# A change to a kernel

A Trainium2 kernel in raw Bass. Each change is traced through the code before it is run; then its result is given, and at the end why.

## The inputs

From the reference program:

~~~python
kernel_name = 'mk_dlrm_tower_d1_rec_r8_a581c6'
~~~

The reference program's inputs, by name, type and shape:

~~~text
r_dense_features: float32 [2048, 128]
ids: int32 [2048, 26]
tbl_0: float32 [1250, 128]
tbl_1: float32 [125000, 128]
tbl_2: float32 [12500, 128]
tbl_3: float32 [1250, 128]
tbl_4: float32 [1000, 128]
tbl_5: float32 [1250, 128]
tbl_6: float32 [1250, 128]
tbl_7: float32 [12500, 128]
tbl_8: float32 [1250, 128]
tbl_9: float32 [1000, 128]
tbl_10: float32 [1250, 128]
tbl_11: float32 [1000, 128]
tbl_12: float32 [1000, 128]
tbl_13: float32 [12500, 128]
tbl_14: float32 [1000, 128]
tbl_15: float32 [1250, 128]
tbl_16: float32 [1250, 128]
tbl_17: float32 [12500, 128]
tbl_18: float32 [12500, 128]
tbl_19: float32 [1250, 128]
tbl_20: float32 [1000, 128]
tbl_21: float32 [1000, 128]
tbl_22: float32 [1250, 128]
tbl_23: float32 [12500, 128]
tbl_24: float32 [12500, 128]
tbl_25: float32 [1000, 128]
W_top1: float32 [607, 512]
b_top1: float32 [512]
W_top2: float32 [512, 256]
b_top2: float32 [256]
W_top3: float32 [256, 1]
~~~

## The kernel

This version passes the check below. Parts that the changes do not touch are left out, as marked.

~~~python
from contextlib import ExitStack
import concourse.bass as bass
from concourse import mybir
BATCH, DIM = 2048, 128
ROWS = (1250, 125000, 12500, 1250, 1000, 1250, 1250, 12500, 1250, 1000, 1250, 1000, 1000, 12500, 1000, 1250,
        1250, 12500, 12500, 1250, 1000, 1000, 1250, 12500, 12500, 1000)
FIELDS = len(ROWS)
SHORT, LONG = 1000, 1250
LONGS = [f for f in range(FIELDS) if ROWS[f] == LONG][:1]
ONE_HOT = [f for f in range(FIELDS) if ROWS[f] == SHORT] + LONGS
GATHERED = [f for f in range(FIELDS) if f not in ONE_HOT]
PART_ROWS = 125
EVEN_ROWS = PART_ROWS // 16 * 16
VECTORS = FIELDS + 1
DENSE = VECTORS - 1
PAIRS = VECTORS * (VECTORS - 1) // 2
DELTAS = VECTORS // 2
TILE = 128
TILES = 2
CHUNK = TILES * TILE
CHUNKS = BATCH // CHUNK
ALL_TILES = CHUNKS * TILES
BANK = 512
QUADS = 4
COUPLE = 2
PRODUCT = COUPLE * VECTORS
HALF_ARRAY = 64
PRODUCT_ROWS = HALF_ARRAY + PRODUCT
CHUNK_GROUPS = CHUNK // QUADS
STEP_GROUPS = 8
TILE_STEPS = TILE // QUADS // STEP_GROUPS
CHUNK_STEPS = TILES * TILE_STEPS
BATCH_SIZES = (4, 4, 3, 3, 3)
TILE_ROWS = len(GATHERED)
TILE_BATCHES = len(BATCH_SIZES)
assert sum(BATCH_SIZES) == TILE_ROWS
CHUNK_BATCHES = TILES * TILE_BATCHES
RING = TILES * TILE_ROWS
TILE_SLOTS = 3
PAIR = BANK // CHUNK
HOT = len(ONE_HOT)
HOT_PAIRS = -(-HOT // PAIR)
WIDTHS = [min(PAIR, HOT - PAIR * j) for j in range(HOT_PAIRS)]
PARTS = [ROWS[ONE_HOT[PAIR * j]] // PART_ROWS for j in range(HOT_PAIRS)]
FIRST_PART = [sum(WIDTHS[n] * PARTS[n] for n in range(j)) for j in range(HOT_PAIRS + 1)]
FIRST_MASK = [sum(PARTS[:j]) for j in range(HOT_PAIRS + 1)]
MASKS = FIRST_MASK[-1]
MASK_RING = 8
ID_RING = 5
BANKS = 4
KINDS = [ROWS[SHORT_] // PART_ROWS for SHORT_ in (ONE_HOT[0], ONE_HOT[-1])]
HIDDEN1, HIDDEN2 = 512, 256
PAIR_TILES = 3
PAIR_ROWS = PAIRS // PAIR_TILES
KTILES = PAIR_TILES + 1
MTILES1, MTILES2 = HIDDEN1 // 128, HIDDEN2 // 128
HALVES = 2
STRIP = 32
HALF = CHUNK // HALVES
HALF_GROUPS = CHUNK_GROUPS // HALVES
Y_ROWS = STRIP + 1
WRAP = VECTORS + DELTAS - 1
SLOT = QUADS * CHUNK_GROUPS
SLOTS = VECTORS * WRAP + (VECTORS + 1) * (VECTORS - 1) + 1
FIRST_SLOT = VECTORS * (WRAP - DELTAS)
SCRATCH_DMAS = 2 * QUADS
def tile_batch(b):
    first = sum(BATCH_SIZES[:b])
    return range(first, first + BATCH_SIZES[b])
# ... lines 70 to 72 left out
def part_of(h, k):
    j, m = divmod(h, PAIR)
    return FIRST_PART[j] + m * PARTS[j] + k
def build(nc, dense, ids, ids_of_field, tables, w1, b1, w2, b2, w3, out):
    fp32, fp32r, int32 = mybir.dt.float32, mybir.dt.float32r, mybir.dt.int32
    ALU, ACT = mybir.AluOpType, mybir.ActivationFunctionType
    scratch = [nc.dram_tensor(f"scratch{n}", (SLOTS, QUADS, CHUNK_GROUPS), fp32, kind="Internal").ap()
               for n in range(2)]
    with ExitStack() as ctx:
        def sb(name, shape, dt=fp32):
            return ctx.enter_context(nc.sbuf_tensor(name, shape, dt))
        def ps(name, shape):
            return ctx.enter_context(nc.psum_tensor(name, shape, fp32))
        def sem(name):
            return ctx.enter_context(nc.semaphore(name))
# ... lines 88 to 92 left out
        high = sb("high", [PART_ROWS, FIRST_PART[-1], DIM], fp32r)
        low = sb("low", [PART_ROWS, FIRST_PART[-1], DIM], fp32r)
# ... lines 95 to 97 left out
        dense_sb = sb("dense_sb", [DIM, 2, CHUNK])
        features = sb("features", [128, KTILES, CHUNK])
        w1_sb = sb("w1_sb", [128, KTILES, HIDDEN1])
        w2_sb = sb("w2_sb", [128, MTILES1, HIDDEN2])
        w3_sb = sb("w3_sb", [128, MTILES2])
        b1_sb = sb("b1_sb", [128, MTILES1])
        b2_sb = sb("b2_sb", [128, MTILES2])
        hidden1 = sb("hidden1", [128, MTILES1, CHUNK])
        hidden2 = sb("hidden2", [128, MTILES2, CHUNK])
# ... lines 107 to 112 left out
        def stage(h):
            for place, hs in spare:
                if h in hs:
                    at = sum(PARTS[before // PAIR] for before in hs[:hs.index(h)]) * DIM
                    return place[:, at:at + PARTS[h // PAIR] * DIM].rearrange("p (k d) -> p k d", d=DIM)
        moved = ps("moved", [128, BANK])
        banks = ps("banks", [128, BANKS, BANK])
        mlp = ps("mlp", [128, 2, BANK])
        row_of = ps("row_of", [128, BANK])
        ids_loaded = [sem(f"ids_loaded{n}") for n in range(2)]
        hot_ids_loaded = [sem(f"hot_ids_loaded{n}") for n in range(ID_RING)]
        dense_loaded = [sem(f"dense_loaded{n}") for n in range(2)]
        table_loaded = [sem(f"table_loaded{n}") for n in range(HOT)]
        weights_loaded = sem("weights_loaded")
        constants_made = sem("constants_made")
        rows_loaded = [sem(f"rows_loaded{b}") for b in range(CHUNK_BATCHES)]
        rows_numbered = sem("rows_numbered")
        high_made = sem("high_made")
        low_made = sem("low_made")
        weights_summed = sem("weights_summed")
        mask_made = sem("mask_made")
        mask_used = sem("mask_used")
        pair_kept = sem("pair_kept")
        dense_placed = sem("dense_placed")
        dense_kept = sem("dense_kept")
        batch_ready = sem("batch_ready")
        batch_kept = sem("batch_kept")
        step_ready = sem("step_ready")
        step_kept = sem("step_kept")
        scratch_written = sem("scratch_written")
        pairs_loaded = sem("pairs_loaded")
        first_ready = sem("first_ready")
        first_kept = sem("first_kept")
        second_ready = sem("second_ready")
        second_kept = sem("second_kept")
        y_ready = sem("y_ready")
        y_kept = sem("y_kept")
        out_written = sem("out_written")
        WEIGHTS = 7
        CONSTANTS = 4
# ... lines 153 to 156 left out
            whole = vectors[:, first:first + 1, v:v + 1]
            return bass.AP(whole.tensor, whole.offset,
                           [list(whole.ap[0]), [1, count], [(second - first) * VECTORS, TILES], [VECTORS, TILE]])
        def write_quad(engine, c, q):
            couple, s = divmod(q, COUPLE)
            block_row, block_column = HALF_ARRAY * couple + VECTORS * s, VECTORS * (COUPLE - 1 - s)
            for rows_, columns, slot in (
                ((0, VECTORS - 1), (0, VECTORS - 1), VECTORS * (WRAP - VECTORS + 1)),
                ((DELTAS + 1, VECTORS), (VECTORS - DELTAS, VECTORS), (VECTORS + 1) * (DELTAS + 1)),
            ):
                height, width = rows_[1] - rows_[0], columns[1] - columns[0]
                into = bass.AP(scratch[c % 2].tensor, slot * SLOT + q * CHUNK_GROUPS,
                               [[(VECTORS + 1) * SLOT, height], [VECTORS * SLOT, width], [1, CHUNK_GROUPS]])
                engine.dma_start(into, products[block_row + rows_[0]:block_row + rows_[1],
                                                block_column + columns[0]:block_column + columns[1], :])\
                    .then_inc(scratch_written, 16)
        def second_of(c, m):
            return mlp[:, m, 0:CHUNK] if c < CHUNKS - 2 else banks[:, m, 0:CHUNK]
        def result_of(c):
            return mlp[:, 0, 0:HALF] if c < CHUNKS - 2 else banks[:, MTILES2, 0:HALF]
        block = ctx.enter_context(nc.Block())
        @block.sync
        def _(sp):
# ... lines 180 to 189 left out
            def load_hot_ids(c, j):
                n = c * HOT_PAIRS + j
                if c >= CHUNKS:
                    return
                if n >= ID_RING:
                    c_, j_ = divmod(n - ID_RING, HOT_PAIRS)
                    sp.wait_ge(mask_made, c_ * MASKS + FIRST_MASK[j_ + 1])
                first, size = j * PAIR * CHUNK, WIDTHS[j] * CHUNK
                sp.dma_start(hot_ids[:, n % ID_RING, 0:size],
                             ids_of_field[c:c + 1, first:first + size].broadcast_to([128, size])).then_inc(hot_ids_loaded[n % ID_RING], 16)
# ... lines 200 to 205 left out
            def write_products(c):
                sp.wait_ge(step_kept, (c + 1) * CHUNK_STEPS)
                if c >= 2:
                    sp.wait_ge(pairs_loaded, 16 * (c - 1))
                for q in range(QUADS if c < CHUNKS - 1 else QUADS - 1):
                    write_quad(sp, c, q)
            def load_pairs(c):
                sp.wait_ge(scratch_written, 16 * SCRATCH_DMAS * (c + 1))
                if c:
                    sp.wait_ge(first_ready, MTILES1 * c)
                sp.dma_start(features[0:PAIR_ROWS, 0:PAIR_TILES, :],
                             scratch[c % 2][FIRST_SLOT:FIRST_SLOT + PAIRS, :, :]
                             .rearrange("(k p) q g -> p k (q g)", p=PAIR_ROWS)).then_inc(pairs_loaded, 16)
            def store_y(c):
                if c < 0:
                    return
                sp.wait_ge(y_kept, c + 1)
                for half in range(HALVES):
                    first = c * CHUNK + half * HALF
                    sp.dma_start(out[first:first + HALF, :].rearrange("b o -> o b"),
                                 hidden2[half * STRIP:half * STRIP + 1, 1, 0:HALF]).then_inc(out_written, 16)
            load_ids(0, slice(0, TILES))
            load_hot_ids(0, 0)
            load_table(0)
            load_table(1)
# ... lines 231 to 257 left out
            def chunk(i):
                write_products(i - 1)
                load_pairs(i - 1)
                load_hot_ids(i + 1, 0)
                load_hot_ids(i + 1, 1)
                load_dense(i + 1)
                store_y(i - 2)
                load_hot_ids(i + 1, 2)
                load_hot_ids(i + 1, 3)
                load_hot_ids(i + 1, 4)
            for i in range(1, CHUNKS):
                chunk(i)
            write_products(CHUNKS - 1)
            load_pairs(CHUNKS - 1)
            store_y(CHUNKS - 2)
            store_y(CHUNKS - 1)
            sp.wait_ge(out_written, 16 * HALVES * CHUNKS)
        @block.gpsimd
        def _(pool):
# ... lines 277 to 303 left out
        def _(pe):
            def turn(t, b):
                if t >= ALL_TILES:
                    return
                n = t * TILE_BATCHES + b
                batch = tile_batch(b)
                pe.wait_ge(rows_loaded[t % TILES * TILE_BATCHES + b], (t // TILES + 1) * 16 * len(batch))
                if n:
                    pe.wait_ge(batch_kept, n)
                for m, v in enumerate(batch):
                    last = nc.tensor.transpose(moved[:, m * TILE:(m + 1) * TILE],
                                               rows[:, (t * TILE_ROWS + v) % RING, :], identity[:, :])
                last.then_inc(batch_ready, 1)
# ... lines 317 to 353 left out
            def first_layer(c, m):
                if c < 0:
                    return
                if m == 0:
                    pe.wait_ge(pairs_loaded, 16 * (c + 1))
                    pe.wait_ge(dense_kept, c + 1)
                    if c == 0:
                        pe.wait_ge(weights_summed, 1)
                    elif c < CHUNKS - 1:
                        pe.wait_ge(second_kept, MTILES2 * c)
                        pe.wait_ge(y_kept, c)
                if m >= 2:
                    pe.wait_ge(first_kept, MTILES1 * c + m - 1)
                for k in range(KTILES):
                    height = PAIR_ROWS if k < PAIR_TILES else DIM
# ... lines 369 to 371 left out
            def second_layer(c, m):
                if c < 0:
                    return
                if m == 0:
                    pe.wait_ge(first_kept, MTILES1 * (c + 1))
                for k in range(MTILES1):
                    last = nc.tensor.matmul(second_of(c, m), w2_sb[:, k, m * 128:(m + 1) * 128], hidden1[:, k, :],
                                            start=(k == 0), stop=(k == MTILES1 - 1))
                last.then_inc(second_ready, 1)
            def second_layer_at_once(c):
                if c == CHUNKS - 2:
                    pe.wait_ge(step_kept, CHUNKS * CHUNK_STEPS)
                else:
                    pe.wait_ge(second_kept, MTILES2 * c)
                for k in range(MTILES1):
                    pe.wait_ge(first_kept, MTILES1 * c + k + 1)
                    for m in range(MTILES2):
                        last = nc.tensor.matmul(second_of(c, m), w2_sb[:, k, m * 128:(m + 1) * 128],
                                                hidden1[:, k, :], start=(k == 0), stop=(k == MTILES1 - 1))
                        if k == MTILES1 - 1:
                            last.then_inc(second_ready, 1)
            def last_layer(c):
                if c < 0:
                    return
                if c == CHUNKS - 1:
                    pe.wait_ge(y_kept, c)
                for m in range(MTILES2):
                    pe.wait_ge(second_kept, MTILES2 * c + m + 1)
                    for half in range(HALVES):
                        groups = slice(half * HALF_GROUPS, (half + 1) * HALF_GROUPS)
                        to = half * STRIP
                        last = nc.tensor.matmul(result_of(c)[to:to + 1, :], w3_sb[:, m:m + 1],
                                                hidden2[:, m, :].rearrange("d (q g) -> d q g", q=QUADS)[:, :, groups],
                                                start=(m == 0), stop=(m == MTILES2 - 1),
                                                tile_position=(0, to))
                last.then_inc(y_ready, 1)
            def first_chunk():
                look_up(0, 0)
                turn(0, 0)
# ... lines 411 to 422 left out
                multiply(0, 1)
                turn(1, 3)
                multiply(0, 2)
                turn(1, 4)
                multiply(0, 3)
                multiply(0, 4)
                turn(2, 0)
                multiply(0, 5)
                multiply(0, 6)
                turn(2, 1)
                multiply(0, 7)
            def chunk(i):
                a_now, b_now, a_next = TILES * i, TILES * i + 1, TILES * (i + 1)
                c = i - 1 if i < CHUNKS - 1 else -1
                look_up(i, 0)
                turn(a_now, 2)
                last_layer(i - 2)
                look_up(i, 1)
                turn(a_now, 3)
                look_up(i, 2)
                turn(a_now, 4)
                look_up(i, 3)
                turn(b_now, 0)
                look_up(i, 4)
                turn(b_now, 1)
                first_layer(c, 0)
                multiply(i, 0)
                turn(b_now, 2)
                first_layer(c, 1)
                multiply(i, 1)
                turn(b_now, 3)
                first_layer(c, 2)
                multiply(i, 2)
                turn(b_now, 4)
                first_layer(c, 3)
                multiply(i, 3)
                multiply(i, 4)
                turn(a_next, 0)
                multiply(i, 5)
                second_layer(c, 0)
                multiply(i, 6)
                turn(a_next, 1)
                second_layer(c, 1)
                multiply(i, 7)
            pe.wait_ge(constants_made, CONSTANTS)
            first_chunk()
            for i in range(1, CHUNKS):
                chunk(i)
            for c in (CHUNKS - 2, CHUNKS - 1):
                for m in range(MTILES1):
                    first_layer(c, m)
                second_layer_at_once(c)
                last_layer(c)
        @block.vector
        def _(dve):
            def split(h):
                dve.wait_ge(high_made, h + 1)
                p = slice(part_of(h, 0), part_of(h, PARTS[h // PAIR]))
                nc.vector.tensor_tensor(low[:, p, :], stage(h)[0:PART_ROWS, :, :], high[:, p, :].bitcast(fp32),
                                        ALU.subtract).then_inc(low_made, 1)
            def make_masks(c, j):
                n = c * HOT_PAIRS + j
                dve.wait_ge(hot_ids_loaded[n % ID_RING], 16 * (n // ID_RING + 1))
                for k in range(PARTS[j]):
                    mask = c * MASKS + FIRST_MASK[j] + k
                    if mask >= MASK_RING:
                        dve.wait_ge(mask_used, mask + 1 - MASK_RING)
                    row = sum(KINDS[:KINDS.index(PARTS[j])]) + k
                    size = WIDTHS[j] * CHUNK
                    nc.vector.tensor_tensor(masks[:, mask % MASK_RING, 0:size],
                                            hot_ids[0:PART_ROWS, n % ID_RING, 0:size],
                                            row_of[0:PART_ROWS, row:row + 1].broadcast_to([PART_ROWS, size]),
                                            ALU.is_equal).then_inc(mask_made, 1)
# ... lines 496 to 502 left out
            def keep_dense(c):
                if c:
                    dve.wait_ge(first_ready, MTILES1 * c)
                else:
                    dve.wait_ge(low_made, HOT)
                dve.wait_ge(dense_loaded[c % 2], 16 * (c // 2 + 1))
                nc.vector.tensor_copy(features[:, PAIR_TILES, :].rearrange("d (q g) -> d q g", q=QUADS),
                                      dense_sb[:, c % 2, :].rearrange("d (g q) -> d q g", q=QUADS))\
                    .then_inc(dense_kept, 1)
            dve.wait_ge(constants_made, CONSTANTS)
            nc.vector.tensor_copy(row_of[:, 0:sum(KINDS)], row_of_int[:, :]).then_inc(rows_numbered, 1)
            dve.wait_ge(rows_numbered, 1)
            make_masks(0, 0)
            split(0)
            split(1)
            for j in range(1, HOT_PAIRS):
                for m in range(WIDTHS[j]):
                    split(PAIR * j + m)
                make_masks(0, j)
            place_dense(0)
            dve.wait_ge(weights_loaded, 16 * WEIGHTS)
            nc.vector.tensor_tensor(w1_sb[:, PAIR_TILES, :], w1_sb[:, PAIR_TILES, :], w1_again[:, :],
                                    ALU.add).then_inc(weights_summed, 1)
# ... lines 526 to 534 left out
        def _(act):
            def round_table(h):
                act.wait_ge(table_loaded[h], 32)
                p = slice(part_of(h, 0), part_of(h, PARTS[h // PAIR]))
                nc.scalar.activation(high[:, p, :], stage(h)[0:PART_ROWS, :, :], ACT.Copy).then_inc(high_made, 1)
            def keep_pair(c, j):
                if j == 0 and c >= 1:
                    act.wait_ge(step_ready, c * CHUNK_STEPS)
                act.wait_ge(mask_used, c * MASKS + FIRST_MASK[j + 1])
                nc.scalar.activation(of_chunk(c, TILE_ROWS + j * PAIR, WIDTHS[j]),
                                     banks[:, j % BANKS, 0:WIDTHS[j] * CHUNK]
                                     .rearrange("d (v t s) -> d v t s", v=WIDTHS[j], t=TILES), ACT.Copy)\
                    .then_inc(pair_kept, 1)
# ... lines 548 to 562 left out
            def keep_step(c, s):
                n = c * CHUNK_STEPS + s
                first = s * STEP_GROUPS
                if n == 0:
                    act.wait_ge(low_made, HOT)
                if s == 0 and c:
                    act.wait_ge(scratch_written, 16 * SCRATCH_DMAS * c)
                act.wait_ge(step_ready, n + 1)
                nc.scalar.activation(
                    products[0:PRODUCT_ROWS, ::-1, first:first + STEP_GROUPS].rearrange("p x g -> p g x"),
                    banks[0:PRODUCT_ROWS, s % BANKS, 0:STEP_GROUPS * PRODUCT]
                    .rearrange("p (g x) -> p g x", g=STEP_GROUPS),
                    ACT.Copy).then_inc(step_kept, 1)
            def keep_first(c, m):
                if c < 0:
                    return
                if m == 0 and c:
                    act.wait_ge(second_ready, MTILES2 * c)
                act.wait_ge(first_ready, MTILES1 * c + m + 1)
                nc.scalar.activation(hidden1[:, m, :], mlp[:, m % 2, 0:CHUNK], ACT.Relu, bias=b1_sb[:, m:m + 1])\
                    .then_inc(first_kept, 1)
            def keep_second(c, m):
                if c < 0:
                    return
                if m == 0:
                    if c == 0:
                        act.wait_ge(weights_summed, 1)
                    else:
                        act.wait_ge(out_written, 16 * HALVES * c)
                act.wait_ge(second_ready, MTILES2 * c + m + 1)
                nc.scalar.activation(hidden2[:, m, :], second_of(c, m), ACT.Relu, bias=b2_sb[:, m:m + 1])\
                    .then_inc(second_kept, 1)
            def keep_y(c):
                if c < 0:
                    return
                act.wait_ge(y_ready, c + 1)
                nc.scalar.activation(
                    hidden2[0:Y_ROWS, 1, 0:HALF].rearrange("o (g q) -> o q g", q=QUADS),
                    result_of(c)[0:Y_ROWS, :].rearrange("o (q g) -> o q g", q=QUADS), ACT.Copy).then_inc(y_kept, 1)
            def first_chunk():
                round_table(0)
                round_table(1)
                round_table(2)
                round_table(3)
                keep_pair(0, 0)
                keep_batch(0, 0)
                round_table(4)
                round_table(5)
                keep_pair(0, 1)
                keep_batch(0, 1)
                round_table(6)
                round_table(7)
                keep_pair(0, 2)
                keep_batch(0, 2)
                keep_batch(0, 3)
                round_table(8)
                keep_pair(0, 3)
                keep_batch(0, 4)
                keep_batch(1, 0)
                keep_pair(0, 4)
                keep_batch(1, 1)
                keep_step(0, 0)
                keep_batch(1, 2)
                keep_step(0, 1)
                keep_batch(1, 3)
                keep_step(0, 2)
                keep_batch(1, 4)
                keep_step(0, 3)
                keep_step(0, 4)
                keep_batch(2, 0)
                keep_step(0, 5)
                keep_step(0, 6)
                keep_batch(2, 1)
                keep_step(0, 7)
            def chunk(i):
                a_now, b_now, a_next = TILES * i, TILES * i + 1, TILES * (i + 1)
                c = i - 1 if i < CHUNKS - 1 else -1
                keep_pair(i, 0)
                keep_batch(a_now, 2)
                keep_y(i - 2)
# ... lines 643 to 647 left out
                keep_batch(b_now, 0)
                keep_pair(i, 4)
                keep_batch(b_now, 1)
                keep_first(c, 0)
                keep_step(i, 0)
                keep_batch(b_now, 2)
                keep_first(c, 1)
                keep_step(i, 1)
                keep_batch(b_now, 3)
                keep_first(c, 2)
                keep_step(i, 2)
                keep_batch(b_now, 4)
                keep_first(c, 3)
                keep_step(i, 3)
                keep_step(i, 4)
                keep_batch(a_next, 0)
                keep_step(i, 5)
                keep_second(c, 0)
                keep_step(i, 6)
                keep_batch(a_next, 1)
                keep_second(c, 1)
                keep_step(i, 7)
            first_chunk()
            act.wait_ge(weights_loaded, 16 * WEIGHTS)
            for i in range(1, CHUNKS):
                chunk(i)
            act.wait_ge(step_kept, CHUNKS * CHUNK_STEPS)
            write_quad(act, CHUNKS - 1, QUADS - 1)
            for c in (CHUNKS - 2, CHUNKS - 1):
                for m in range(MTILES1):
                    keep_first(c, m)
                for m in range(MTILES2):
                    keep_second(c, m)
                keep_y(c)
def _w1_order():
    at = {}
    for a in range(VECTORS):
# ... lines 685 to 693 left out
def kernel(**inputs):
# ... lines 695 to 700 left out
    def declare(name, a):
        arrays[f"in_{name}_dram"] = _np.ascontiguousarray(a)
        return nc.dram_tensor(f"in_{name}_dram", a.shape, _mybir.dt.from_np(a.dtype), kind="ExternalInput").ap()
# ... lines 704 to 714 left out
    out = nc.dram_tensor("out_0_dram", (BATCH, 1), _mybir.dt.float32, kind="ExternalOutput").ap()
# ... lines 716 to 719 left out
~~~

## The check

Each version is built for the chip and then run in the instruction-level simulator with its race detector on. The run must end, and the outputs must be finite and agree with the reference within bounds. A version can fail by a data race, a semaphore race, a deadlock, NaN or inf, wrong values, a read of memory that it has not written, or a refusal by the build. The simulator fills memory that was never written with NaN and refuses most reads of bytes that still belong to an earlier tile.

## Change 1, to the kernel above

~~~diff
--- before.py
+++ after.py
@@ -20,6 +20,7 @@
 CHUNK = TILES * TILE
 CHUNKS = BATCH // CHUNK
 ALL_TILES = CHUNKS * TILES
+LAST = CHUNKS - 1
 BANK = 512
 QUADS = 4
 COUPLE = 2
@@ -45,6 +46,7 @@
 FIRST_PART = [sum(WIDTHS[n] * PARTS[n] for n in range(j)) for j in range(HOT_PAIRS + 1)]
 FIRST_MASK = [sum(PARTS[:j]) for j in range(HOT_PAIRS + 1)]
 MASKS = FIRST_MASK[-1]
+COPIED_PARTS = 2 * BANK // DIM
 MASK_RING = 8
 ID_RING = 5
 BANKS = 4
@@ -63,7 +65,8 @@
 SLOT = QUADS * CHUNK_GROUPS
 SLOTS = VECTORS * WRAP + (VECTORS + 1) * (VECTORS - 1) + 1
 FIRST_SLOT = VECTORS * (WRAP - DELTAS)
-SCRATCH_DMAS = 2 * QUADS
+QUAD_DMAS = 2
+SCRATCH_DMAS = QUAD_DMAS * QUADS
 def tile_batch(b):
     first = sum(BATCH_SIZES[:b])
     return range(first, first + BATCH_SIZES[b])
@@ -118,6 +121,7 @@
         moved = ps("moved", [128, BANK])
         banks = ps("banks", [128, BANKS, BANK])
         mlp = ps("mlp", [128, 2, BANK])
+        copied = mlp[:, :, :].rearrange("p a b -> p (a b)").rearrange("p (k d) -> p k d", d=DIM)
         row_of = ps("row_of", [128, BANK])
         ids_loaded = [sem(f"ids_loaded{n}") for n in range(2)]
         hot_ids_loaded = [sem(f"hot_ids_loaded{n}") for n in range(ID_RING)]
@@ -128,6 +132,7 @@
         rows_loaded = [sem(f"rows_loaded{b}") for b in range(CHUNK_BATCHES)]
         rows_numbered = sem("rows_numbered")
         high_made = sem("high_made")
+        table_copied = sem("table_copied")
         low_made = sem("low_made")
         weights_summed = sem("weights_summed")
         mask_made = sem("mask_made")
@@ -140,7 +145,9 @@
         step_ready = sem("step_ready")
         step_kept = sem("step_kept")
         scratch_written = sem("scratch_written")
+        last_written = sem("last_written")
         pairs_loaded = sem("pairs_loaded")
+        half_loaded = [sem(f"half_loaded{n}") for n in range(HALVES)]
         first_ready = sem("first_ready")
         first_kept = sem("first_kept")
         second_ready = sem("second_ready")
@@ -157,7 +164,9 @@
             whole = vectors[:, first:first + 1, v:v + 1]
             return bass.AP(whole.tensor, whole.offset,
                            [list(whole.ap[0]), [1, count], [(second - first) * VECTORS, TILES], [VECTORS, TILE]])
-        def write_quad(engine, c, q):
+        def write_quad(engine, c, q, written, half=None):
+            groups = slice(0, CHUNK_GROUPS) if half is None else groups_of(half)
+            at = q * CHUNK_GROUPS if half is None else half * HALF + q * HALF_GROUPS
             couple, s = divmod(q, COUPLE)
             block_row, block_column = HALF_ARRAY * couple + VECTORS * s, VECTORS * (COUPLE - 1 - s)
             for rows_, columns, slot in (
@@ -165,15 +174,16 @@
                 ((DELTAS + 1, VECTORS), (VECTORS - DELTAS, VECTORS), (VECTORS + 1) * (DELTAS + 1)),
             ):
                 height, width = rows_[1] - rows_[0], columns[1] - columns[0]
-                into = bass.AP(scratch[c % 2].tensor, slot * SLOT + q * CHUNK_GROUPS,
-                               [[(VECTORS + 1) * SLOT, height], [VECTORS * SLOT, width], [1, CHUNK_GROUPS]])
+                into = bass.AP(scratch[c % 2].tensor, slot * SLOT + at,
+                               [[(VECTORS + 1) * SLOT, height], [VECTORS * SLOT, width],
+                                [1, groups.stop - groups.start]])
                 engine.dma_start(into, products[block_row + rows_[0]:block_row + rows_[1],
-                                                block_column + columns[0]:block_column + columns[1], :])\
-                    .then_inc(scratch_written, 16)
-        def second_of(c, m):
-            return mlp[:, m, 0:CHUNK] if c < CHUNKS - 2 else banks[:, m, 0:CHUNK]
-        def result_of(c):
-            return mlp[:, 0, 0:HALF] if c < CHUNKS - 2 else banks[:, MTILES2, 0:HALF]
+                                                block_column + columns[0]:block_column + columns[1], groups])\
+                    .then_inc(written, 16)
+        def groups_of(half):
+            return slice(half * HALF_GROUPS, (half + 1) * HALF_GROUPS)
+        def samples_of(half):
+            return slice(half * HALF, (half + 1) * HALF)
         block = ctx.enter_context(nc.Block())
         @block.sync
         def _(sp):
@@ -207,8 +217,8 @@
                 sp.wait_ge(step_kept, (c + 1) * CHUNK_STEPS)
                 if c >= 2:
                     sp.wait_ge(pairs_loaded, 16 * (c - 1))
-                for q in range(QUADS if c < CHUNKS - 1 else QUADS - 1):
-                    write_quad(sp, c, q)
+                for q in range(QUADS):
+                    write_quad(sp, c, q, scratch_written)
             def load_pairs(c):
                 sp.wait_ge(scratch_written, 16 * SCRATCH_DMAS * (c + 1))
                 if c:
@@ -224,6 +234,28 @@
                     first = c * CHUNK + half * HALF
                     sp.dma_start(out[first:first + HALF, :].rearrange("b o -> o b"),
                                  hidden2[half * STRIP:half * STRIP + 1, 1, 0:HALF]).then_inc(out_written, 16)
+            def write_last(half):
+                sp.wait_ge(step_kept, LAST * CHUNK_STEPS + (half + 1) * TILE_STEPS)
+                if half == 0:
+                    sp.wait_ge(pairs_loaded, 16 * (LAST - 1))
+                for q in range(QUADS if half == 0 else QUADS - 1):
+                    write_quad(sp, LAST, q, scratch_written, half)
+            def load_last(half):
+                if half:
+                    sp.wait_ge(scratch_written, 16 * (SCRATCH_DMAS * (LAST + 2) - QUAD_DMAS))
+                    sp.wait_ge(last_written, 16 * QUAD_DMAS)
+                else:
+                    sp.wait_ge(scratch_written, 16 * SCRATCH_DMAS * (LAST + 1))
+                    sp.wait_ge(first_ready, MTILES1 * LAST)
+                sp.dma_start(features[0:PAIR_ROWS, 0:PAIR_TILES, samples_of(half)],
+                             scratch[LAST % 2][FIRST_SLOT:FIRST_SLOT + PAIRS, :, :]
+                             .rearrange("(k p) q g -> p k (q g)", p=PAIR_ROWS)[:, :, samples_of(half)])\
+                    .then_inc(half_loaded[half], 16)
+            def store_last(half):
+                first = LAST * CHUNK + half * HALF
+                sp.wait_ge(y_kept, LAST + half + 1)
+                sp.dma_start(out[first:first + HALF, :].rearrange("b o -> o b"),
+                             hidden2[0:1, 1, samples_of(half)]).then_inc(out_written, 16)
             load_ids(0, slice(0, TILES))
             load_hot_ids(0, 0)
             load_table(0)
@@ -267,10 +299,13 @@
                 load_hot_ids(i + 1, 4)
             for i in range(1, CHUNKS):
                 chunk(i)
-            write_products(CHUNKS - 1)
-            load_pairs(CHUNKS - 1)
-            store_y(CHUNKS - 2)
-            store_y(CHUNKS - 1)
+            write_last(0)
+            load_last(0)
+            store_y(LAST - 1)
+            write_last(1)
+            load_last(1)
+            store_last(0)
+            store_last(1)
             sp.wait_ge(out_written, 16 * HALVES * CHUNKS)
         @block.gpsimd
         def _(pool):
@@ -359,7 +394,7 @@
                     pe.wait_ge(dense_kept, c + 1)
                     if c == 0:
                         pe.wait_ge(weights_summed, 1)
-                    elif c < CHUNKS - 1:
+                    else:
                         pe.wait_ge(second_kept, MTILES2 * c)
                         pe.wait_ge(y_kept, c)
                 if m >= 2:
@@ -375,35 +410,57 @@
                 if m == 0:
                     pe.wait_ge(first_kept, MTILES1 * (c + 1))
                 for k in range(MTILES1):
-                    last = nc.tensor.matmul(second_of(c, m), w2_sb[:, k, m * 128:(m + 1) * 128], hidden1[:, k, :],
+                    last = nc.tensor.matmul(mlp[:, m, 0:CHUNK], w2_sb[:, k, m * 128:(m + 1) * 128], hidden1[:, k, :],
                                             start=(k == 0), stop=(k == MTILES1 - 1))
                 last.then_inc(second_ready, 1)
-            def second_layer_at_once(c):
-                if c == CHUNKS - 2:
-                    pe.wait_ge(step_kept, CHUNKS * CHUNK_STEPS)
-                else:
-                    pe.wait_ge(second_kept, MTILES2 * c)
-                for k in range(MTILES1):
-                    pe.wait_ge(first_kept, MTILES1 * c + k + 1)
-                    for m in range(MTILES2):
-                        last = nc.tensor.matmul(second_of(c, m), w2_sb[:, k, m * 128:(m + 1) * 128],
-                                                hidden1[:, k, :], start=(k == 0), stop=(k == MTILES1 - 1))
-                        if k == MTILES1 - 1:
-                            last.then_inc(second_ready, 1)
             def last_layer(c):
                 if c < 0:
                     return
-                if c == CHUNKS - 1:
-                    pe.wait_ge(y_kept, c)
                 for m in range(MTILES2):
                     pe.wait_ge(second_kept, MTILES2 * c + m + 1)
                     for half in range(HALVES):
-                        groups = slice(half * HALF_GROUPS, (half + 1) * HALF_GROUPS)
                         to = half * STRIP
-                        last = nc.tensor.matmul(result_of(c)[to:to + 1, :], w3_sb[:, m:m + 1],
-                                                hidden2[:, m, :].rearrange("d (q g) -> d q g", q=QUADS)[:, :, groups],
+                        last = nc.tensor.matmul(mlp[to:to + 1, 0, 0:HALF], w3_sb[:, m:m + 1],
+                                                hidden2[:, m, :].rearrange("d (q g) -> d q g", q=QUADS)[:, :, groups_of(half)],
                                                 start=(m == 0), stop=(m == MTILES2 - 1),
                                                 tile_position=(0, to))
+                last.then_inc(y_ready, 1)
+            def last_layers(half):
+                firsts, seconds = MTILES1 * (LAST + half), MTILES2 * (LAST + half)
+                for m in range(MTILES1):
+                    if m == 0:
+                        pe.wait_ge(half_loaded[half], 16)
+                        if half == 0:
+                            pe.wait_ge(dense_kept, CHUNKS)
+                            pe.wait_ge(second_kept, seconds)
+                            pe.wait_ge(y_kept, LAST)
+                    if m >= 2:
+                        pe.wait_ge(first_kept, firsts + m - 1)
+                    for k in range(KTILES):
+                        height = PAIR_ROWS if k < PAIR_TILES else DIM
+                        last = nc.tensor.matmul(mlp[:, m % 2, 0:HALF], w1_sb[0:height, k, m * 128:(m + 1) * 128],
+                                                features[0:height, k, samples_of(half)],
+                                                start=(k == 0), stop=(k == KTILES - 1))
+                    last.then_inc(first_ready, 1)
+                if half == 0:
+                    pe.wait_ge(step_kept, CHUNKS * CHUNK_STEPS)
+                else:
+                    pe.wait_ge(second_kept, seconds)
+                for k in range(MTILES1):
+                    pe.wait_ge(first_kept, firsts + k + 1)
+                    for m in range(MTILES2):
+                        last = nc.tensor.matmul(banks[:, m, 0:HALF], w2_sb[:, k, m * 128:(m + 1) * 128],
+                                                hidden1[:, k, samples_of(half)],
+                                                start=(k == 0), stop=(k == MTILES1 - 1))
+                        if k == MTILES1 - 1:
+                            last.then_inc(second_ready, 1)
+                if half:
+                    pe.wait_ge(y_kept, LAST + half)
+                for m in range(MTILES2):
+                    pe.wait_ge(second_kept, seconds + m + 1)
+                    last = nc.tensor.matmul(banks[0:1, MTILES2, 0:HALF], w3_sb[:, m:m + 1],
+                                            hidden2[:, m, samples_of(half)],
+                                            start=(m == 0), stop=(m == MTILES2 - 1))
                 last.then_inc(y_ready, 1)
             def first_chunk():
                 look_up(0, 0)
@@ -423,17 +480,46 @@
                 multiply(0, 1)
                 turn(1, 3)
                 multiply(0, 2)
+                multiply(0, 3)
                 turn(1, 4)
-                multiply(0, 3)
                 multiply(0, 4)
-                turn(2, 0)
                 multiply(0, 5)
                 multiply(0, 6)
+                multiply(0, 7)
+            def second_chunk():
+                look_up(1, 0)
+                turn(2, 0)
+                look_up(1, 1)
                 turn(2, 1)
-                multiply(0, 7)
+                look_up(1, 2)
+                turn(2, 2)
+                look_up(1, 3)
+                turn(2, 3)
+                look_up(1, 4)
+                turn(2, 4)
+                first_layer(0, 0)
+                turn(3, 0)
+                multiply(1, 0)
+                first_layer(0, 1)
+                turn(3, 1)
+                multiply(1, 1)
+                first_layer(0, 2)
+                turn(3, 2)
+                multiply(1, 2)
+                first_layer(0, 3)
+                turn(3, 3)
+                multiply(1, 3)
+                second_layer(0, 0)
+                turn(3, 4)
+                second_layer(0, 1)
+                multiply(1, 4)
+                multiply(1, 5)
+                turn(4, 0)
+                multiply(1, 6)
+                multiply(1, 7)
+                turn(4, 1)
             def chunk(i):
                 a_now, b_now, a_next = TILES * i, TILES * i + 1, TILES * (i + 1)
-                c = i - 1 if i < CHUNKS - 1 else -1
                 look_up(i, 0)
                 turn(a_now, 2)
                 last_layer(i - 2)
@@ -445,45 +531,79 @@
                 turn(b_now, 0)
                 look_up(i, 4)
                 turn(b_now, 1)
-                first_layer(c, 0)
+                first_layer(i - 1, 0)
                 multiply(i, 0)
                 turn(b_now, 2)
-                first_layer(c, 1)
+                first_layer(i - 1, 1)
                 multiply(i, 1)
                 turn(b_now, 3)
-                first_layer(c, 2)
+                first_layer(i - 1, 2)
                 multiply(i, 2)
                 turn(b_now, 4)
-                first_layer(c, 3)
+                first_layer(i - 1, 3)
                 multiply(i, 3)
                 multiply(i, 4)
                 turn(a_next, 0)
                 multiply(i, 5)
-                second_layer(c, 0)
+                second_layer(i - 1, 0)
                 multiply(i, 6)
                 turn(a_next, 1)
-                second_layer(c, 1)
+                second_layer(i - 1, 1)
                 multiply(i, 7)
+            def last_chunk():
+                a_now, b_now = TILES * LAST, TILES * LAST + 1
+                look_up(LAST, 0)
+                turn(a_now, 2)
+                last_layer(LAST - 2)
+                look_up(LAST, 1)
+                turn(a_now, 3)
+                look_up(LAST, 2)
+                turn(a_now, 4)
+                look_up(LAST, 3)
+                turn(b_now, 0)
+                look_up(LAST, 4)
+                turn(b_now, 1)
+                first_layer(LAST - 1, 0)
+                multiply(LAST, 0)
+                first_layer(LAST - 1, 1)
+                multiply(LAST, 1)
+                turn(b_now, 2)
+                multiply(LAST, 2)
+                first_layer(LAST - 1, 2)
+                multiply(LAST, 3)
+                turn(b_now, 3)
+                first_layer(LAST - 1, 3)
+                second_layer(LAST - 1, 0)
+                second_layer(LAST - 1, 1)
+                turn(b_now, 4)
+                last_layer(LAST - 1)
+                multiply(LAST, 4)
+                multiply(LAST, 5)
+                multiply(LAST, 6)
+                multiply(LAST, 7)
             pe.wait_ge(constants_made, CONSTANTS)
             first_chunk()
-            for i in range(1, CHUNKS):
+            second_chunk()
+            for i in range(2, LAST):
                 chunk(i)
-            for c in (CHUNKS - 2, CHUNKS - 1):
-                for m in range(MTILES1):
-                    first_layer(c, m)
-                second_layer_at_once(c)
-                last_layer(c)
+            last_chunk()
+            for half in range(HALVES):
+                last_layers(half)
         @block.vector
         def _(dve):
             def split(h):
                 dve.wait_ge(high_made, h + 1)
-                p = slice(part_of(h, 0), part_of(h, PARTS[h // PAIR]))
-                nc.vector.tensor_tensor(low[:, p, :], stage(h)[0:PART_ROWS, :, :], high[:, p, :].bitcast(fp32),
-                                        ALU.subtract).then_inc(low_made, 1)
-            def make_masks(c, j):
+                dve.wait_ge(table_copied, h + 1)
+                for first, last, whole in ((0, COPIED_PARTS, copied), (COPIED_PARTS, PARTS[h // PAIR], stage(h))):
+                    if first < last:
+                        p = slice(part_of(h, first), part_of(h, last))
+                        done = nc.vector.tensor_tensor(low[:, p, :], whole[0:PART_ROWS, first:last, :],
+                                                       high[:, p, :].bitcast(fp32), ALU.subtract)
+                done.then_inc(low_made, 1)
+            def make_masks(c, j, ks=None):
                 n = c * HOT_PAIRS + j
                 dve.wait_ge(hot_ids_loaded[n % ID_RING], 16 * (n // ID_RING + 1))
-                for k in range(PARTS[j]):
+                for k in ks or range(PARTS[j]):
                     mask = c * MASKS + FIRST_MASK[j] + k
                     if mask >= MASK_RING:
                         dve.wait_ge(mask_used, mask + 1 - MASK_RING)
@@ -506,8 +626,9 @@
                 else:
                     dve.wait_ge(low_made, HOT)
                 dve.wait_ge(dense_loaded[c % 2], 16 * (c // 2 + 1))
-                nc.vector.tensor_copy(features[:, PAIR_TILES, :].rearrange("d (q g) -> d q g", q=QUADS),
-                                      dense_sb[:, c % 2, :].rearrange("d (g q) -> d q g", q=QUADS))\
+                halves = 1 if c < LAST else HALVES
+                nc.vector.tensor_copy(features[:, PAIR_TILES, :].rearrange("d (h q g) -> d h q g", h=halves, q=QUADS),
+                                      dense_sb[:, c % 2, :].rearrange("d (h g q) -> d h q g", h=halves, q=QUADS))\
                     .then_inc(dense_kept, 1)
             dve.wait_ge(constants_made, CONSTANTS)
             nc.vector.tensor_copy(row_of[:, 0:sum(KINDS)], row_of_int[:, :]).then_inc(rows_numbered, 1)
@@ -515,10 +636,13 @@
             make_masks(0, 0)
             split(0)
             split(1)
-            for j in range(1, HOT_PAIRS):
-                for m in range(WIDTHS[j]):
-                    split(PAIR * j + m)
-                make_masks(0, j)
+            split(2)
+            for j in range(1, HOT_PAIRS - 1):
+                make_masks(0, j, range(0, 4))
+                split(PAIR * j + 1)
+                make_masks(0, j, range(4, PARTS[j]))
+                split(PAIR * j + 2)
+            make_masks(0, HOT_PAIRS - 1)
             place_dense(0)
             dve.wait_ge(weights_loaded, 16 * WEIGHTS)
             nc.vector.tensor_tensor(w1_sb[:, PAIR_TILES, :], w1_sb[:, PAIR_TILES, :], w1_again[:, :],
@@ -537,6 +661,12 @@
                 act.wait_ge(table_loaded[h], 32)
                 p = slice(part_of(h, 0), part_of(h, PARTS[h // PAIR]))
                 nc.scalar.activation(high[:, p, :], stage(h)[0:PART_ROWS, :, :], ACT.Copy).then_inc(high_made, 1)
+            def copy_table(h):
+                act.wait_ge(table_loaded[h], 32)
+                if h:
+                    act.wait_ge(low_made, h)
+                nc.scalar.activation(copied[0:PART_ROWS, :, :], stage(h)[0:PART_ROWS, 0:COPIED_PARTS, :], ACT.Copy)\
+                    .then_inc(table_copied, 1)
             def keep_pair(c, j):
                 if j == 0 and c >= 1:
                     act.wait_ge(step_ready, c * CHUNK_STEPS)
@@ -590,7 +720,7 @@
                     else:
                         act.wait_ge(out_written, 16 * HALVES * c)
                 act.wait_ge(second_ready, MTILES2 * c + m + 1)
-                nc.scalar.activation(hidden2[:, m, :], second_of(c, m), ACT.Relu, bias=b2_sb[:, m:m + 1])\
+                nc.scalar.activation(hidden2[:, m, :], mlp[:, m, 0:CHUNK], ACT.Relu, bias=b2_sb[:, m:m + 1])\
                     .then_inc(second_kept, 1)
             def keep_y(c):
                 if c < 0:
@@ -598,24 +728,52 @@
                 act.wait_ge(y_ready, c + 1)
                 nc.scalar.activation(
                     hidden2[0:Y_ROWS, 1, 0:HALF].rearrange("o (g q) -> o q g", q=QUADS),
-                    result_of(c)[0:Y_ROWS, :].rearrange("o (q g) -> o q g", q=QUADS), ACT.Copy).then_inc(y_kept, 1)
+                    mlp[0:Y_ROWS, 0, 0:HALF].rearrange("o (q g) -> o q g", q=QUADS), ACT.Copy).then_inc(y_kept, 1)
+            def keep_last(half):
+                firsts, seconds = MTILES1 * (LAST + half), MTILES2 * (LAST + half)
+                samples = samples_of(half)
+                if half == 0:
+                    act.wait_ge(second_ready, seconds)
+                for m in range(MTILES1):
+                    act.wait_ge(first_ready, firsts + m + 1)
+                    nc.scalar.activation(hidden1[:, m, samples], mlp[:, m % 2, 0:HALF], ACT.Relu,
+                                         bias=b1_sb[:, m:m + 1]).then_inc(first_kept, 1)
+                if half == 0:
+                    act.wait_ge(out_written, 16 * HALVES * LAST)
+                for m in range(MTILES2):
+                    act.wait_ge(second_ready, seconds + m + 1)
+                    nc.scalar.activation(hidden2[:, m, samples], banks[:, m, 0:HALF], ACT.Relu,
+                                         bias=b2_sb[:, m:m + 1]).then_inc(second_kept, 1)
+                act.wait_ge(y_ready, LAST + half + 1)
+                nc.scalar.activation(
+                    hidden2[0:1, 1, samples].rearrange("o (g q) -> o q g", q=QUADS),
+                    banks[0:1, MTILES2, 0:HALF].rearrange("o (q g) -> o q g", q=QUADS), ACT.Copy).then_inc(y_kept, 1)
             def first_chunk():
+                copy_table(0)
                 round_table(0)
                 round_table(1)
+                copy_table(1)
                 round_table(2)
+                copy_table(2)
                 round_table(3)
+                copy_table(3)
                 keep_pair(0, 0)
                 keep_batch(0, 0)
                 round_table(4)
+                copy_table(4)
                 round_table(5)
+                copy_table(5)
                 keep_pair(0, 1)
                 keep_batch(0, 1)
                 round_table(6)
+                copy_table(6)
                 round_table(7)
+                copy_table(7)
                 keep_pair(0, 2)
                 keep_batch(0, 2)
                 keep_batch(0, 3)
                 round_table(8)
+                copy_table(8)
                 keep_pair(0, 3)
                 keep_batch(0, 4)
                 keep_batch(1, 0)
@@ -626,17 +784,46 @@
                 keep_step(0, 1)
                 keep_batch(1, 3)
                 keep_step(0, 2)
+                keep_step(0, 3)
                 keep_batch(1, 4)
-                keep_step(0, 3)
                 keep_step(0, 4)
-                keep_batch(2, 0)
                 keep_step(0, 5)
                 keep_step(0, 6)
+                keep_step(0, 7)
+            def second_chunk():
+                keep_pair(1, 0)
+                keep_batch(2, 0)
+                keep_pair(1, 1)
                 keep_batch(2, 1)
-                keep_step(0, 7)
+                keep_pair(1, 2)
+                keep_batch(2, 2)
+                keep_pair(1, 3)
+                keep_batch(2, 3)
+                keep_pair(1, 4)
+                keep_batch(2, 4)
+                keep_first(0, 0)
+                keep_batch(3, 0)
+                keep_step(1, 0)
+                keep_first(0, 1)
+                keep_batch(3, 1)
+                keep_step(1, 1)
+                keep_first(0, 2)
+                keep_batch(3, 2)
+                keep_step(1, 2)
+                keep_first(0, 3)
+                keep_batch(3, 3)
+                keep_step(1, 3)
+                keep_second(0, 0)
+                keep_batch(3, 4)
+                keep_second(0, 1)
+                keep_step(1, 4)
+                keep_step(1, 5)
+                keep_batch(4, 0)
+                keep_step(1, 6)
+                keep_step(1, 7)
+                keep_batch(4, 1)
             def chunk(i):
                 a_now, b_now, a_next = TILES * i, TILES * i + 1, TILES * (i + 1)
-                c = i - 1 if i < CHUNKS - 1 else -1
                 keep_pair(i, 0)
                 keep_batch(a_now, 2)
                 keep_y(i - 2)
@@ -648,37 +835,66 @@
                 keep_batch(b_now, 0)
                 keep_pair(i, 4)
                 keep_batch(b_now, 1)
-                keep_first(c, 0)
+                keep_first(i - 1, 0)
                 keep_step(i, 0)
                 keep_batch(b_now, 2)
-                keep_first(c, 1)
+                keep_first(i - 1, 1)
                 keep_step(i, 1)
                 keep_batch(b_now, 3)
-                keep_first(c, 2)
+                keep_first(i - 1, 2)
                 keep_step(i, 2)
                 keep_batch(b_now, 4)
-                keep_first(c, 3)
+                keep_first(i - 1, 3)
                 keep_step(i, 3)
                 keep_step(i, 4)
                 keep_batch(a_next, 0)
                 keep_step(i, 5)
-                keep_second(c, 0)
+                keep_second(i - 1, 0)
                 keep_step(i, 6)
                 keep_batch(a_next, 1)
-                keep_second(c, 1)
+                keep_second(i - 1, 1)
                 keep_step(i, 7)
+            def last_chunk():
+                a_now, b_now = TILES * LAST, TILES * LAST + 1
+                keep_pair(LAST, 0)
+                keep_batch(a_now, 2)
+                keep_y(LAST - 2)
+                keep_pair(LAST, 1)
+                keep_batch(a_now, 3)
+                keep_pair(LAST, 2)
+                keep_batch(a_now, 4)
+                keep_pair(LAST, 3)
+                keep_batch(b_now, 0)
+                keep_pair(LAST, 4)
+                keep_batch(b_now, 1)
+                keep_first(LAST - 1, 0)
+                keep_step(LAST, 0)
+                keep_first(LAST - 1, 1)
+                keep_step(LAST, 1)
+                keep_batch(b_now, 2)
+                keep_step(LAST, 2)
+                keep_first(LAST - 1, 2)
+                keep_step(LAST, 3)
+                keep_batch(b_now, 3)
+                keep_first(LAST - 1, 3)
+                keep_second(LAST - 1, 0)
+                keep_second(LAST - 1, 1)
+                keep_batch(b_now, 4)
+                keep_y(LAST - 1)
+                keep_step(LAST, 4)
+                keep_step(LAST, 5)
+                keep_step(LAST, 6)
+                keep_step(LAST, 7)
             first_chunk()
             act.wait_ge(weights_loaded, 16 * WEIGHTS)
-            for i in range(1, CHUNKS):
+            second_chunk()
+            for i in range(2, LAST):
                 chunk(i)
+            last_chunk()
             act.wait_ge(step_kept, CHUNKS * CHUNK_STEPS)
-            write_quad(act, CHUNKS - 1, QUADS - 1)
-            for c in (CHUNKS - 2, CHUNKS - 1):
-                for m in range(MTILES1):
-                    keep_first(c, m)
-                for m in range(MTILES2):
-                    keep_second(c, m)
-                keep_y(c)
+            write_quad(act, LAST, QUADS - 1, last_written, 1)
+            for half in range(HALVES):
+                keep_last(half)
 def _w1_order():
     at = {}
     for a in range(VECTORS):
~~~

### Trace

1. Hunks in order.
- Constants: `LAST = 7`, `COPIED_PARTS = 2*512//128 = 8`, `QUAD_DMAS = 2`, `SCRATCH_DMAS` still 8.
- `copied` views both `mlp` banks as [128, 8, 128]. New semaphores: `table_copied`, `last_written`, `half_loaded[2]`.
- `write_quad` takes a semaphore and a half. `second_of` and `result_of` go.
- sync: `write_last`, `load_last` and `store_last` replace the tail.
- tensor: `second_layer_at_once` goes; `last_layers(half)`, `second_chunk` and `last_chunk` come; turns move.
- vector: `split` reads `copied`; the `make_masks`/`split` order changes; `keep_dense` gets a half layout for chunk 7.
- scalar: `copy_table`, `keep_last` and a matching reorder.

2. Numbers. Eight fields have 1000 rows, plus one long field: HOT = 9, widths 2,2,2,2,1, PARTS 8,8,8,8,10, MASKS 42. CHUNK 256, CHUNKS 8, CHUNK_GROUPS 64, HALF 128, HALF_GROUPS 32, TILE_STEPS 4, MTILES1 4, MTILES2 2.

3. `copied` reuse. Does a copy overwrite data that `split` still reads? `copy_table(h)` has `act.wait_ge(low_made, h)`, so split h-1 is finished; `split(h)` waits `table_copied` h+1. For h = 8 there are two subtracts: parts 0..7 from PSUM, parts 8..9 from `stage(8)`. Only the second increments `low_made`. The Trainium skill states that VectorE is strict FIFO with an instruction held until the pipe drains, so the later completion covers the earlier one. Each subtract has one PSUM input at most, which the PSUM page permits, and the copy writes fp32.

4. First tensor write to `mlp`: `first_layer(0, 0)` waits `dense_kept` 1, and `keep_dense(0)` waits `low_made` HOT. All nine copies and splits precede it, in both banks. Staging reuse behind `low_made` also covers the copy's read, since each split waited for `table_copied`.

5. Does the new start deadlock? Vector: masks 0..7, split 0, 1, 2, masks 8..11 (`mask_used` 1..4), split 3, masks 12..15, split 4, masks 16..19, split 5, and so on; j = 3 gives splits 7 and 8, so all nine run. Scalar: copy 0, rounds 0 and 1, copy 1, round 2, copy 2, round 3, copy 3, then `keep_pair(0, 0)`, which needs `mask_used` 8. Split 2 needs only copy 2, and copy 3 needs `low_made` 3. Masks 8..11 need the first lookup, whose fields 0 and 1 were split. Split 4 needs copy 4, after `keep_pair(0, 0)`, whose masks already exist. Split 6 needs copy 6, after `keep_pair(0, 1)` with `mask_used` 16; masks 12..15 come before split 4. Split 8 needs copy 8, after `keep_pair(0, 2)` with `mask_used` 24; masks 20..23 are before split 6. No printed cycle. The bodies of `look_up` and part of `first_chunk` are left out.

6. Turn order. Chunk 0 tensor: m2, m3, turn(1,4), m4..m7; scalar: steps 2, 3, batch(1,4), steps 4..7. Chunk 1 alternates lookup j with turn(2,j), and scalar alternates pair j with batch(2,j). Then first 0, turn(3,0), m0 meets first 0, batch(3,0), step 0. second 0, turn(3,4), second 1, m4 meets second 0, batch(3,4), second 1, step 4. Turn(3,4) precedes m4, so tile 3 is complete. The end does turn(4,0) and turn(4,1), and chunk 2 starts at turn(4,2). `batch_kept` counts stay consecutive. The waits inside `multiply` and `keep_batch` are unseen.

7. Slots: tile 2 uses slot 2 and tile 3 slot 0. Could tile 3 overwrite tile 0 early? `keep_pair(1, 0)` waits `step_ready` 8, before any batch of tile 3.

8. Middle trip, i = 4: `first_layer(3, 0)` waits `second_kept` 6 and `y_kept` 3. `last_layer(2)` came earlier in the same chunk, and `keep_y(2)` makes `y_kept` 3.

9. Last chunk. `first_layer(6,*)` now runs inside it. Tensor: first 0, m0, first 1, m1, turn(15,2), m2, first 2, m3, turn(15,3), first 3, second 0, second 1, turn(15,4), last 6, m4..m7. Scalar has the same order. `keep_second(6, 0)` waits `out_written` 192, supplied by `store_y(5)` in sync's chunk 7, which waits `y_kept` 6, made near this chunk's start. No circle appears.

10. Products. `write_last(0)` waits `step_kept` 60 and reads groups 0..31, while steps 4..7 write groups 32..63. Is that a WAR? The bytes differ. `write_last(1)` and the scalar queue's quad wait `step_kept` 64.

11. Scratch counts. Before the tail 7*128 = 896. Half 0 adds 8*16, giving 1024, the value `load_last(0)` awaits before half 1 is issued. Half 1 on sync adds 6*16: 1120 = 16*(72-2). The scalar quad gives `last_written` 32. No later increment can satisfy an earlier threshold. Old scratch[1] readers: `pairs_loaded` 96 covers chunk 5; the scalar queue inherits that through `first_layer(5)` and the later steps.

12. Layout. A slot has 256 elements; half h, quad q starts at 128h+32q and ends within 256. The load takes columns 128h..128h+127. `keep_dense(7)` writes `(h q g)` from `(h g q)`, the same order. Outputs turn `(q g)` into `(g q)` for samples 128h+4g+q. These agree.

13. Feature WAR: `load_last(0)` and `keep_dense(7)` wait `first_ready` 28. `load_last(1)` follows on sync and touches other columns from those half 0 reads.

14. `last_layers`: firsts 28 then 32, seconds 14 then 16. Half 0 waits `second_kept` 14, `y_kept` 7 and `step_kept` 64 before `banks`. Does half 1 hit `mlp` early? Half 0's second layer waited `first_kept` 32. Half 1 waits `second_kept` 16 for banks 0 and 1, and `y_kept` 8 for bank 2.

15. `keep_last(0)` waits `second_ready` 14 before `hidden1`, and `out_written` 224 before `hidden2`; the seven earlier chunks make 14 stores = 224. Its `y_ready` 8 protects `hidden2` from tensor reads. Half 1 uses columns 128..255, clear of `store_last(0)`. Stores wait `y_kept` 8 and 9; the final wait 256 equals 16 stores.

16. Could sync block before `load_last(1)`? `last_written` comes from scalar's DMA issued before `keep_last(0)`, so it does not depend on that load.

17. The riskiest access is `copied` over `mlp`; `act.wait_ge(low_made, h)` and `dve.wait_ge(low_made, HOT)` close it. With no fault found in printed lines, the forecast is a pass, with the unseen waits in `multiply`, `look_up` and `keep_batch` as remaining risk.

Verdict before the run: it passes the check (chance of passing: 82 in 100).

### Result

The version passed the check. It also gave the right result on a Trainium2 chip.

## Why change 1 passed

A near version failed with a semaphore race:

~~~text
SemaphoreRace: SP (I-300) increments semaphore 146:pairs_loaded from 128 to 144 and is not ordered after PE (I-4546)'s wait for it >= 128, which can be met by SP (I-287) (incremented it to 128) and also by this update: on hardware the wait may pass after either.
~~~

From that version to this one:

~~~diff
--- before.py
+++ after.py
@@ -148,4 +148,5 @@
         last_written = sem("last_written")
         pairs_loaded = sem("pairs_loaded")
+        half_loaded = [sem(f"half_loaded{n}") for n in range(HALVES)]
         first_ready = sem("first_ready")
         first_kept = sem("first_kept")
@@ -250,5 +251,5 @@
                              scratch[LAST % 2][FIRST_SLOT:FIRST_SLOT + PAIRS, :, :]
                              .rearrange("(k p) q g -> p k (q g)", p=PAIR_ROWS)[:, :, samples_of(half)])\
-                    .then_inc(pairs_loaded, 16)
+                    .then_inc(half_loaded[half], 16)
             def store_last(half):
                 first = LAST * CHUNK + half * HALF
@@ -429,5 +430,5 @@
                 for m in range(MTILES1):
                     if m == 0:
-                        pe.wait_ge(pairs_loaded, 16 * (LAST + half + 1))
+                        pe.wait_ge(half_loaded[half], 16)
                         if half == 0:
                             pe.wait_ge(dense_kept, CHUNKS)
~~~

The riskiest place is sync's pair of half loads. After `load_last(0)` issues, sync waits for `y_kept` 7 in `store_y(LAST - 1)`, `step_kept` 64 in `write_last(1)`, and `scratch_written` 1120 and `last_written` 32 in `load_last(1)`. None of these is a wait on half 0's own semaphore or depends on the tensor engine having passed its wait for half 0, so sync issues the second load without having waited for the first load's own increment. Half 0 itself is safe from chunk 6's load, because it waits `first_ready` 28.

The near version put both halves on `pairs_loaded`, and tensor waited `16 * (LAST + half + 1)`, which is 128 for half 0. Seven earlier chunk loads give 112, half 0 gives 128 and half 1 gives 144. The message names exactly this: SP I-300, raising 128 to 144, is not ordered after the tensor wait for 128, which I-287 was meant to meet.

The rule comes from the message, and the Trainium skill's DMA page supplies the mechanism: each DMA's 16 is made of separate increments, so a second DMA's early ones can fill the first's count while its data is still landing.

Here `half_loaded[half]` gives each load its own semaphore, and `pe.wait_ge(half_loaded[half], 16)` needs all 16 from that one DMA. The old kernel loaded the last chunk once, behind `first_ready`, so no second load was in flight. The near version on a chip: not run.

The trace in hindsight. The forecast was right, but the deciding place was never tested: step 1 lists `half_loaded[2]`, and steps 11 to 16 never ask why each half has its own semaphore. Step 11's count argument covers only the scratch semaphores, where sync waits for 1024 before issuing half 1.

Step 3 is false in "with an instruction held until the pipe drains": the skill page holds an instruction only under a start-quadrant condition, and calls the DRAIN no data-visibility fence; strict FIFO does stand. The pass settles that the checker accepts one increment for split 8's two subtracts.

Step 7's "tile 2 uses slot 2 and tile 3 slot 0" rested on left-out lines. The waits in `multiply`, `look_up` and `keep_batch` raised no complaint.

To carry over. When a change splits one DMA load into two that may be in flight together, check that the consumer's wait for the first cannot be filled by the second: for example with separate semaphores, or with the second issue ordered after that wait or after the first load's completion.
